# A change to a kernel

A Trainium2 kernel in Tile for eight cores. Each change is traced through the code before it is run; then its result is given, and at the end why.

## The inputs

From the reference program:

~~~python
kernel_name = 'mk_sandwich_d1_jaxref_r8_f4ca7e'
~~~

The reference program's inputs, by name, type and shape, before any split over the cores:

~~~text
L0_attn_x: bfloat16 [8, 512, 128]
L0_attn_w_q: bfloat16 [16, 64, 128]
L0_attn_w_k: bfloat16 [16, 64, 128]
L0_attn_w_v: bfloat16 [16, 64, 128]
L0_attn_w_o: bfloat16 [1024, 128]
L0_ffn_wqkv: bfloat16 [2, 128, 1536]
L0_ffn_q_scale: bfloat16 [2, 64]
L0_ffn_k_scale: bfloat16 [2, 64]
L0_ffn_wo: bfloat16 [2, 512, 128]
L0_ffn_ln_g: bfloat16 [2, 128]
L0_ffn_ln_b: bfloat16 [2, 128]
L0_ffn_w1: bfloat16 [2, 128, 682]
L0_ffn_b1: bfloat16 [2, 682]
L0_ffn_w2: bfloat16 [2, 341, 128]
L0_ffn_b2: bfloat16 [2, 128]
~~~

## The kernel

This version passes the check below. Lines that stand in the diff are not repeated here, as marked.

~~~python
import math
import numpy as np
import ml_dtypes
import concourse.bass as bass
from concourse import mybir
BF = mybir.dt.bfloat16
F32 = mybir.dt.float32
AF = mybir.ActivationFunctionType
OP = mybir.AluOpType
AX = mybir.AxisListType
T = 512
HID = 341
SET_E = "natural_log_exp_and_others"
SET_G = "gelu_and_others"
def input_shard_spec():
    return {"L0_attn_x": (("core_a", "core_b", "hbm"), None, None)}
def _const_mats():
    eye = np.eye(128, dtype=np.float64)
    cen = eye - 1.0 / 128
    cl = cen.copy()
    cl[64:] = 0
    cu = cen.copy()
    cu[:64] = 0
    ones = np.full((128, 128), 1.0 / 128)
    brow = np.zeros((128, 128))
    brow[0] = 1
    brow[32] = 1
    blk = np.zeros((128, 2))
    blk[:64, 0] = 1
    blk[64:, 1] = 1
    key = np.arange(128)[:, None]
    q = np.arange(64)[None, :]
# ... lines 33 to 42 stand in the diff
    half = np.arange(0, dh, 2, dtype=np.float32)
    inv = (1.0 / 10000.0 ** (half / dh)).astype(np.float32)
    t = np.arange(T, dtype=np.float32)
    fr = t[:, None] * inv[None, :]
    fr = np.concatenate([fr, fr], axis=-1).astype(np.float64)
    base = ((half + 0.4 * dh) / (1.4 * dh)).astype(np.float64)
    power = (t.astype(np.float64) - T // 2) / 32.0
    sc = base[None, :] ** power[:, None]
    sc = np.concatenate([sc, sc], axis=-1)
    sgn = np.where(np.arange(dh) < 32, -1.0, 1.0)
    a = np.stack([np.cos(fr) * sc, np.cos(fr) / sc], axis=1)
    b = np.stack([np.sin(fr) * sc * sgn, np.sin(fr) / sc * sgn], axis=1)
    a = a.reshape(4, 128, 2, 64).transpose(1, 0, 2, 3).reshape(128, 512)
    b = b.reshape(4, 128, 2, 64).transpose(1, 0, 2, 3).reshape(128, 512)
    return np.concatenate([a, b], axis=1).astype(np.float32)
def kernel(tc, ins, outs):
    nc = tc.nc
    PS = bass.MemoryType.PSUM
    x = ins["L0_attn_x"]
    out = outs[0]
    ca, cb = _const_mats()
    ca_d = nc.inline_tensor(ca, name="const_a")
    cb_d = nc.inline_tensor(cb, name="const_b")
    rope_d = nc.inline_tensor(_rope_tables(), name="const_rope")
# ... lines 67 to 77 stand in the diff
            ld = nc.scalar.preload_act_table_set(table)
            for i in phase["insts"]:
                tc.add_manual_dep(ld.ins, i.ins.name, nosync, reason="table order")
            phase["load"], phase["insts"] = ld, []
        def act(o, i, f, **kw):
            r = nc.scalar.activation(o, i, f, **kw)
            if phase["load"] is not None:
                tc.add_manual_dep(r.ins, phase["load"].ins.name, nosync, reason="table order")
            phase["insts"].append(r)
            return r
        def M(name="psm"):
            return psM.tile([128, 512], F32, name=name, tag="M")
        xT = cst.tile([128, T], BF, name="xT")
        wT = [cst.tile([128, 1024], BF, name=f"w{i}T") for i in range(3)]
        cat = cst.tile([128, ca_d.shape[1]], BF, name="cat")
        cbt = cst.tile([128, cb_d.shape[1]], BF, name="cbt")
        rope = cst.tile([128, 2, 4, 2, 64], F32, name="rope")
        nc.scalar.dma_start(out=cat[:], in_=ca_d[:, :])
        nc.sync.dma_start_transpose(out=xT[:].unsqueeze(1), in_=x[0])
        for wt, nm in zip(wT, ("L0_attn_w_q", "L0_attn_w_k", "L0_attn_w_v")):
            nc.sync.dma_start_transpose(out=wt[:].unsqueeze(1), in_=ins[nm][:, :, :].flatten_outer_dims())
        new_phase(SET_E)
        eye = cat[:, 0:128]
        cen = cat[:, 128:256]
        ones = cat[:, 256:384]
        blk = cat[:, 384:386]
# ... lines 104 to 118 stand in the diff
        b1z = cst.tile([128, 2, 6, 128], BF, name="b1z")
        V1 = cst.tile([128, 4, 16, 65], BF, name="V1")
# ... lines 121 to 173 stand in the diff
        xn = cst.tile([128, T], BF, name="xn")
        QT = cst.tile([128, 8, T], BF, name="QT")
        KT = cst.tile([128, 8, T], BF, name="KT")
        OT = cst.tile([128, 8, T], BF, name="OT")
# ... lines 178 to 183 stand in the diff
            dps = M("xps")
# ... lines 185 to 257 stand in the diff
                    for j in range(2):
                        for par in range(2):
                            hl = 2 * j + par
                            nc.tensor.matmul(
                                O[:, hl * 65:hl * 65 + 65],
                                lhsT=P[:, par, bi, j, :],
                                rhs=V1[:, kb, 4 * qd + hl, :],
# ... lines 265 to 293 stand in the diff
                o = 32 * hf
                s2 = qk_s[:, l, :, 32 - o:64 - o].unsqueeze(1).to_broadcast([128, 4, 2, 32])
                nc.gpsimd.tensor_tensor(tabB[:, l, :, :, o:o + 32], rope[:, 1, :, :, o:o + 32], s2, OP.mult)
        def prep_ffn(l):
            if l == 0:
                nc.vector.tensor_copy(vecf[:], vecs[:])
            for ag in range(2):
                dst = w1g[:, l, 3 * ag:3 * ag + 3].rearrange("p a b -> p (a b)")[:, 0:HID]
                nc.gpsimd.tensor_scalar(dst, w1[:, l, ag * HID:(ag + 1) * HID], vecf[:, 0, l:l + 1], None, OP.mult)
                bps = M("b1ps")
                nc.tensor.matmul(bps[0:1, 0:HID], lhsT=vecs[:, 1, l:l + 1], rhs=w1[:, l, ag * HID:(ag + 1) * HID], start=True, stop=True)
                full = wk.tile([1, HID], F32, name="b1full")
                nc.vector.tensor_tensor(full[:], bps[0:1, 0:HID], b1r[:, l, ag * HID:(ag + 1) * HID], OP.add)
# ... lines 307 to 320 stand in the diff
            ap = M("aps")
            for p in range(8):
                nc.tensor.matmul(ap[:, :n], lhsT=wo1c[:, p, :], rhs=OT[:, p, cs], start=(p == 0), stop=(p == 7))
            rs = ln_rs(ap[:, :n], n)
# ... lines 325 to 421 stand in the diff
                p = M("gp")
                for ci in range(3):
                    s = slice(ci * 128, (ci + 1) * 128)
                    nc.tensor.matmul(p[:, s], lhsT=b1z[:, l, 3 * ag + ci], rhs=brow, start=True, stop=False)
                    nc.tensor.matmul(p[:, s], lhsT=w1g[:, l, 3 * ag + ci], rhs=hn[:], start=False, stop=True)
# ... lines 427 to 494 stand in the diff
~~~

## The check

Each version is built for the chip and then run in the instruction-level simulator with its race detector on. The run must end, and the outputs must be finite and agree with the reference within bounds. A version can fail by a data race, a semaphore race, a deadlock, NaN or inf, wrong values, a read of memory that it has not written, or a refusal by the build. The simulator fills memory that was never written with NaN and refuses most reads of bytes that still belong to an earlier tile. Tile gives a tile its slot at its first write; tiles of one tag take their slots in the order in which the code first writes them, while other ready work may be reordered; a deadlock over slots is found when the kernel is built. The race detector takes semaphore waits and drains, with what follows from them, as order. Queue order serves between TensorE's matmuls and transposes, except in the row-tile case below; on another engine it does not order a compute instruction's write after an earlier compute instruction's read, whatever the distance. It also counts as data races, when nothing orders them, two engines on one PSUM bank and 32-partition quadrant, reads included; two matmuls from different row tiles of one tiling mode into one bank and quadrant; and two Pool instructions in which different Q7 cores both read or both write the same 16 partitions, the cores being counted from each operand's start partition. A wait on an engine's compute instruction covers its earlier compute instructions. Most reads of SBUF or PSUM bytes last written under another tensor's name are refused, padding included.

## Change 1, to the kernel above

~~~diff
--- before.py
+++ after.py
@@ -33,10 +33,14 @@
     ok = (key - q >= 0) & (key - q <= 64)
     m = np.where(ok, 0.0, -1e30)
     m_first = np.where(ok & (key >= 64), 0.0, -1e30)
-    std = np.concatenate([m, m] * 2, axis=1)
-    first = np.concatenate([m_first, m] * 2, axis=1)
+    std = np.concatenate([m, m] * 4, axis=1)
+    first = np.concatenate([m_first, m] * 4, axis=1)
+    el = eye.copy()
+    el[64:] = 0
+    eu = eye.copy()
+    eu[:64] = 0
     a = np.concatenate([eye, cen, ones, blk], axis=1)
-    b = np.concatenate([cl, cu, brow, std, first], axis=1)
+    b = np.concatenate([cl, cu, brow, std, first, el, eu], axis=1)
     return a.astype(ml_dtypes.bfloat16), b.astype(ml_dtypes.bfloat16)
 def _rope_tables():
     dh = 64
@@ -67,11 +71,9 @@
     nosync = mybir.DependencyInfo(mybir.DependencyClass.NoSync, mybir.DependencyReason.DATA)
     with (
         tc.tile_pool(name="cst", bufs=1) as cst,
-        tc.tile_pool(name="wk", bufs=3) as wk,
+        tc.tile_pool(name="wk", bufs=4) as wk,
         tc.tile_pool(name="pp", bufs=6) as pp,
-        tc.tile_pool(name="psS", bufs=2, space=PS) as psS,
-        tc.tile_pool(name="psO", bufs=1, space=PS) as psO,
-        tc.tile_pool(name="psM", bufs=3, space=PS) as psM,
+        tc.tile_pool(name="psM", bufs=8, space=PS) as psM,
     ):
         phase = {"load": None, "insts": []}
         def new_phase(table):
@@ -104,15 +106,16 @@
         cen_l = cbt[:, 0:128]
         cen_u = cbt[:, 128:256]
         brow = cbt[:, 256:384]
-        m_std = cbt[:, 384:640]
-        m_first = cbt[:, 640:896]
+        m_std = cbt[:, 384:896]
+        m_first = cbt[:, 896:1408]
+        eye_l = cbt[:, 1408:1536]
+        eye_u = cbt[:, 1536:1664]
         wqkv = cst.tile([128, 2, 1536], BF, name="wqkv")
         qk_s = cst.tile([128, 2, 2, 64], BF, name="qk_s")
         wo1 = cst.tile([128, 8, 128], BF, name="wo1")
-        woz = cst.tile([128, 2, 2, 4, 128], BF, name="woz")
+        wo = cst.tile([128, 2, 4, 128], BF, name="wo")
         w1 = cst.tile([128, 2, 2 * HID], BF, name="w1")
-        w2z = cst.tile([128, 2, 2, 3, 128], BF, name="w2z")
-        w2f = cst.tile([128, 3, 128], BF, name="w2f")
+        w2 = cst.tile([128, 2, 3, 128], BF, name="w2")
         b1r = cst.tile([1, 2, 2 * HID], BF, name="b1r")
         vecs = cst.tile([128, 3, 2], BF, name="vecs")
         w1g = cst.tile([128, 2, 6, 128], BF, name="w1g")
@@ -121,53 +124,44 @@
         VO = cst.tile([128, 2, 4, 8, 65], BF, name="VO")
         VE = cst.tile([128, 2, 4, 8, 65], BF, name="VE")
         QK = cst.tile([128, 2, 8, 64 + T], BF, name="QK")
-        OTL = cst.tile([128, 2, 4, T + 2], BF, name="OTL")
-        UT = cst.tile([128, 2, 3, T + 2], BF, name="UT")
-        XS0 = cst.tile([128, T + 1], BF, name="XS0")
+        OTL = cst.tile([128, 2, 4, T], BF, name="OTL")
+        UT = cst.tile([128, 2, 3, T], BF, name="UT")
+        XS = [cst.tile([128, T + 1], BF, name=f"XS{i}") for i in range(4)]
         eps = cst.tile([128, 1], F32, name="eps")
         lnb = cst.tile([128, 1], F32, name="lnb")
         nc.vector.memset(eps[:], 1e-5)
+        mhalf = cst.tile([128, 2], F32, name="mhalf")
+        nc.vector.memset(mhalf[:], -0.5)
         nc.vector.memset(lnb[:], 0.5 * 17 * math.log(2.0))
         nc.gpsimd.memset(V1[:, :, :, 64:65], 1.0)
-        nc.gpsimd.memset(woz[:, :, 0, :, 64:128], 0.0)
-        nc.gpsimd.memset(woz[:, :, 1, :, 0:64], 0.0)
-        nc.gpsimd.memset(w2z[:], 0.0)
-        nc.gpsimd.memset(w2f[:, 2], 0.0)
-        nc.vector.memset(XS0[:], 0.0)
+        nc.gpsimd.memset(w2[64:128, :, 2], 0.0)
+        for t_ in XS:
+            nc.vector.memset(t_[64:128, 0:1], 0.0)
         nc.vector.memset(b1z[:], 0.0)
-        nc.vector.memset(w1g[:], 0.0)
+        nc.vector.memset(w1g[:, :, 2:6:3, 85:128], 0.0)
         sp = nc.sync.dma_start
+        sp(out=wo1[:], in_=ins["L0_attn_w_o"][:, :].rearrange("(k p) d -> p k d", p=128))
         sp(out=wqkv[:, 0], in_=ins["L0_ffn_wqkv"][0])
-        sp(out=wo1[:], in_=ins["L0_attn_w_o"][:, :].rearrange("(k p) d -> p k d", p=128))
         sp(out=cbt[:], in_=cb_d[:, :])
         sp(out=rope[:].rearrange("p a b c d -> p (a b c d)"), in_=rope_d[:, :])
         for i, nm in enumerate(("L0_ffn_q_scale", "L0_ffn_k_scale")):
             sp(out=qk_s[:, :, i, :], in_=ins[nm][:, :].partition_broadcast(128))
-        with nc.allow_non_contiguous_dma(reason="small vectors and half rows"):
+        with nc.allow_non_contiguous_dma(reason="small vectors"):
+            sp(out=wo[:], in_=ins["L0_ffn_wo"][:, :, :].rearrange("l (k p) d -> p l k d", p=128))
+            for i, nm in enumerate(("L0_ffn_ln_g", "L0_ffn_ln_b", "L0_ffn_b2")):
+                sp(out=vecs[:, i, :], in_=ins[nm][:, :].rearrange("l p -> p l"), allow_slow_non_contiguous=True)
+            sp(out=w1[:], in_=ins["L0_ffn_w1"][:, :, :].rearrange("l c n -> c l n"))
+            sp(out=b1r[:], in_=ins["L0_ffn_b1"][:, :].unsqueeze(0))
             for l in range(2):
-                if l == 1:
-                    sp(out=wqkv[:, 1], in_=ins["L0_ffn_wqkv"][1])
-                for h in range(2):
-                    c = slice(64 * h, 64 * h + 64)
-                    sp(out=woz[:, l, h, :, c], in_=ins["L0_ffn_wo"][l].rearrange("(k p) d -> p k d", p=128)[:, :, c])
-                if l == 0:
-                    for i, nm in enumerate(("L0_ffn_ln_g", "L0_ffn_ln_b", "L0_ffn_b2")):
-                        sp(out=vecs[:, i, :], in_=ins[nm][:, :].rearrange("l p -> p l"), allow_slow_non_contiguous=True)
-                    sp(out=w1[:], in_=ins["L0_ffn_w1"][:, :, :].rearrange("l c n -> c l n"))
-                    sp(out=b1r[:], in_=ins["L0_ffn_b1"][:, :].unsqueeze(0))
-                    for h in range(2):
-                        c = slice(64 * h, 64 * h + 64)
-                        sp(out=w2z[:, l, h, 0:2, c], in_=ins["L0_ffn_w2"][l][0:256].rearrange("(k p) d -> p k d", p=128)[:, :, c])
-                        sp(out=w2z[:85, l, h, 2, c], in_=ins["L0_ffn_w2"][l][256:341][:, c])
-                else:
-                    sp(out=w2f[:, 0:2], in_=ins["L0_ffn_w2"][l][0:256].rearrange("(k p) d -> p k d", p=128))
-                    sp(out=w2f[:85, 2], in_=ins["L0_ffn_w2"][l][256:341])
+                sp(out=w2[:, l, 0:2], in_=ins["L0_ffn_w2"][l][0:256].rearrange("(k p) d -> p k d", p=128))
+            sp(out=w2[:85, :, 2], in_=ins["L0_ffn_w2"][:, 256:341].rearrange("l p d -> p l d"))
+            sp(out=wqkv[:, 1], in_=ins["L0_ffn_wqkv"][1])
         def ln_rs(dps, n):
             sq = wk.tile([128, 256], BF, name="lnsq")
             nc.scalar.activation(sq[:, :n], dps, AF.Square)
             vps = M("varps")
             nc.tensor.matmul(vps[:, :n], lhsT=ones, rhs=sq[:, :n], start=True, stop=True)
-            rs = wk.tile([128, 256], F32, name="lnrs", bufs=4)
+            rs = wk.tile([128, 256], F32, name="lnrs")
             act(rs[:, :n], vps[:, :n], AF.Ln, bias=eps[:])
             act(rs[:, :n], rs[:, :n], AF.Exp, scale=-0.5)
             return rs
@@ -178,6 +172,16 @@
         RL = cst.tile([128, 16 + 16, 4], F32, name="RL")
         x1 = cst.tile([128, T], BF, name="x1")
         x1n = cst.tile([128, 4, 128], BF, name="x1n")
+        vecf = cst.tile([128, 3, 2], F32, name="vecf")
+        wo1c = cst.tile([128, 8, 128], BF, name="wo1c")
+        wsum = cst.tile([128, 8], F32, name="wsum")
+        tabA = cst.tile([128, 2, 4, 2, 64], BF, name="tabA")
+        tabB = cst.tile([128, 2, 4, 2, 64], BF, name="tabB")
+        w2c = cst.tile([128, 3, 128], BF, name="w2c")
+        w2s = cst.tile([128, 3], F32, name="w2s")
+        mine = cst.tile([128, 4, 128], BF, name="mine")
+        every = [cst.tile([128, 8, 256], BF, name=f"every{h}") for h in range(2)]
+        st = {"proj": [0, 0], "att": [0] * 4, "step": [0] * 4, "prep": 0}
         def project(h):
             c0 = 256 * h
             cs = slice(c0, c0 + 256)
@@ -185,73 +189,77 @@
             nc.tensor.matmul(dps[:, :256], lhsT=cen, rhs=xT[:, cs], start=True, stop=True)
             rs = ln_rs(dps[:, :256], 256)
             nc.vector.tensor_tensor(xn[:, cs], dps[:, :256], rs[:, :256], OP.mult)
-            k = 0
-            def qk(qd):
-                nonlocal k
+            yield
+            k = h
+            for qd in range(4):
                 for dst, w in ((QT, wT[0]), (KT, wT[1])):
                     ps = M("qkps")
                     p3 = ps[:].rearrange("p (a t) -> p a t", a=2)
                     for i in range(2):
                         p = 2 * qd + i
                         nc.tensor.matmul(p3[:, i, :], lhsT=w[:, p * 128:(p + 1) * 128], rhs=xn[:, cs], start=True, stop=True)
+                    k += 1
                     if k % 2 == 0 and h == 0:
                         nc.scalar.activation(dst[:, 2 * qd:2 * qd + 2, cs], p3, AF.Copy)
                     else:
                         nc.vector.tensor_copy(dst[:, 2 * qd:2 * qd + 2, cs], p3)
-                    k += 1
-            def v(c, i):
-                nonlocal k
-                ps = M("vps")
-                nc.tensor.matmul(ps[:], lhsT=xn[:, c * 128:(c + 1) * 128], rhs=wT[2][:, i * 512:(i + 1) * 512], start=True, stop=True)
-                src = ps[:].rearrange("p (b d) -> p b d", d=64)
-                if k % 2 == 0 and h == 0:
-                    nc.scalar.activation(V1[:, c, 8 * i:8 * i + 8, 0:64], src, AF.Copy)
-                else:
-                    nc.vector.tensor_copy(V1[:, c, 8 * i:8 * i + 8, 0:64], src)
-                k += 1
-            for qd in range(4):
-                qk(qd)
-                v(2 * h + qd % 2, qd // 2)
-        def norm_O(O, idx):
+                if qd % 2 == 0:
+                    i = qd // 2
+                    for c in (2 * h, 2 * h + 1):
+                        ps = M("vps")
+                        nc.tensor.matmul(ps[:], lhsT=xn[:, c * 128:(c + 1) * 128], rhs=wT[2][:, i * 512:(i + 1) * 512], start=True, stop=True)
+                        src = ps[:].rearrange("p (b d) -> p b d", d=64)
+                        if c == 0:
+                            nc.scalar.activation(V1[:, c, 8 * i:8 * i + 8, 0:64], src, AF.Copy)
+                        else:
+                            nc.vector.tensor_copy(V1[:, c, 8 * i:8 * i + 8, 0:64], src)
+                st["proj"][h] = qd + 1
+                yield
+        def norm_O(O, idx, on):
             o3 = O[:, 0:260].rearrange("p (b d) -> p b d", d=65)
             rl = RL[:, idx, :]
             nc.vector.reciprocal(rl.unsqueeze(2), o3[:, :, 64:65])
-            on = wk.tile([128, 256], BF, name="on", bufs=4)
             nc.vector.tensor_tensor(
-                on[:].rearrange("p (b d) -> p b d", d=64), o3[:, :, 0:64],
+                on.rearrange("p (b d) -> p b d", d=64), o3[:, :, 0:64],
                 rl.unsqueeze(2).to_broadcast([128, 4, 64]), OP.mult,
             )
-            tp = psM.tile([128, 2, 128], BF, name="otps", tag="M")
-            for i in range(2):
+        def transposed(on, n):
+            tp = psM.tile([128, n, 128], BF, name="otps", tag="M")
+            for i in range(n):
                 nc.tensor.transpose(tp[:, i, :], on[:, i * 128:(i + 1) * 128], eye)
             return tp
-        def attn1(c):
-            cs = slice(c * 128, (c + 1) * 128)
-            for qd in range(4):
+        quads = [(c, qd) for c in range(4) for qd in range(4)]
+        def attn_lane():
+            while quads:
+                c, qd = quads.pop(0)
+                while st["proj"][0] <= qd or (c >= 2 and st["proj"][1] <= qd):
+                    yield
+                cs = slice(c * 128, (c + 1) * 128)
                 blocks = list(range(c, -1, -1))
                 groups = [blocks[i:i + 2] for i in range(0, len(blocks), 2)]
                 Ps = []
                 for g in groups:
-                    S = psS.tile([128, 2, 512], F32, name="S", tag="S")
+                    S = [M("Se"), M("So")]
                     n = len(g)
                     for bi, kb in enumerate(g):
                         for j in range(2):
                             for par in range(2):
                                 r0 = par * 64
                                 nc.tensor.matmul(
-                                    S[:, par, (bi * 2 + j) * 128:(bi * 2 + j + 1) * 128],
+                                    S[par][:, (bi * 2 + j) * 128:(bi * 2 + j + 1) * 128],
                                     lhsT=KT[r0:r0 + 64, 2 * qd + j, kb * 128:(kb + 1) * 128],
                                     rhs=QT[r0:r0 + 64, 2 * qd + j, cs],
                                     start=True, stop=True,
                                 )
                     P = pp.tile([128, 2, 2, 2, 128], BF, name="P")
-                    act(P[:, :, 0:n].rearrange("p a b j q -> p a (b j q)"), S[:, :, 0:n * 256], AF.Exp, scale=0.125)
-                    if g[0] == c:
-                        for par in range(2):
+                    for par in range(2):
+                        act(P[:, par, 0:n].rearrange("p b j q -> p (b j q)"), S[par][:, 0:n * 256], AF.Exp, scale=0.125)
+                        if g[0] == c:
                             pv = P[:, par, 0]
                             nc.gpsimd.affine_select(pv, pv, pattern=[[0, 2], [1, 128]], compare_op=OP.is_ge, fill=0.0, base=0, channel_multiplier=-1)
                     Ps.append((g, P))
-                O = psO.tile([128, 512], F32, name="O", tag="O")
+                    yield
+                O = M("O")
                 order = [(kb, bi, P) for g, P in Ps for bi, kb in enumerate(g)]
                 order = order[1:] + order[:1]
                 for ki, (kb, bi, P) in enumerate(order):
@@ -265,29 +273,13 @@
                                 start=(ki == 0 and hl == 0), stop=(ki == len(order) - 1),
                                 skip_group_check=True,
                             )
-                tp = norm_O(O, 4 * c + qd)
+                on = wk.tile([128, 256], BF, name="on")
+                norm_O(O, 4 * c + qd, on[:])
+                yield
+                tp = transposed(on, 2)
                 nc.vector.tensor_copy(OT[:, 2 * qd:2 * qd + 2, cs], tp[:])
-        project(0)
-        attn1(0)
-        attn1(1)
-        project(1)
-        vecf = cst.tile([128, 3, 2], F32, name="vecf")
-        wo1c = cst.tile([128, 8, 128], BF, name="wo1c")
-        wsum = cst.tile([128, 8], F32, name="wsum")
-        tabA = cst.tile([128, 2, 4, 2, 64], BF, name="tabA")
-        tabB = cst.tile([128, 2, 4, 2, 64], BF, name="tabB")
-        w2c = cst.tile([128, 3, 128], BF, name="w2c")
-        w2s = cst.tile([128, 3], F32, name="w2s")
-        def prep0():
-            nc.vector.tensor_reduce(wsum[:], wo1[:], AX.X, OP.add)
-            nc.vector.tensor_scalar(wsum[:], wsum[:], 1.0 / 128, None, OP.mult)
-            nc.vector.tensor_tensor(wo1c[:], wo1[:], wsum[:].unsqueeze(2).to_broadcast([128, 8, 128]), OP.subtract)
-            nc.gpsimd.memset(VO[:, :, :, :, 64:65], 1.0)
-            nc.gpsimd.memset(VE[0:64, :, 0], 0.0)
-            nc.gpsimd.memset(QK[:, :, :, 0:64], 0.0)
-            for t_ in (OTL, UT):
-                nc.gpsimd.memset(t_[:, :, :, 0:1], 0.0)
-                nc.gpsimd.memset(t_[:, :, :, T + 1:T + 2], 0.0)
+                st["att"][c] += 1
+                yield
         def prep_tab(l):
             nc.gpsimd.tensor_tensor(tabA[:, l], rope[:, 0], qk_s[:, l].unsqueeze(1).to_broadcast([128, 4, 2, 64]), OP.mult)
             for hf in range(2):
@@ -307,14 +299,44 @@
                 bz = b1z[:, l, 3 * ag:3 * ag + 3].rearrange("p a b -> p (a b)")
                 nc.vector.tensor_copy(bz[0:1, 0:HID], full[:])
                 nc.vector.tensor_tensor(bz[32:33, 0:HID], full[:], bz[0:1, 0:HID], OP.subtract)
-        def prep_w2c():
-            nc.vector.tensor_reduce(w2s[:], w2f[:], AX.X, OP.add)
+                yield
+        def prep():
+            while st["proj"][1] < 1:
+                yield
+            nc.gpsimd.memset(VO[:, :, :, :, 64:65], 1.0)
+            nc.gpsimd.memset(VE[0:64, :, 0], 0.0)
+            nc.gpsimd.memset(QK[:, :, :, 0:64], 0.0)
+            nc.vector.tensor_reduce(wsum[:], wo1[:], AX.X, OP.add)
+            nc.vector.tensor_scalar(wsum[:], wsum[:], 1.0 / 128, None, OP.mult)
+            yield
+            nc.gpsimd.tensor_tensor(wo1c[:], wo1[:], wsum[:].unsqueeze(2).to_broadcast([128, 8, 128]), OP.subtract)
+            prep_tab(0)
+            while st["att"][2] < 2:
+                yield
+            yield from prep_ffn(0)
+            st["prep"] = 1
+            yield from prep_ffn(1)
+            prep_tab(1)
+            st["prep"] = 2
+            nc.vector.tensor_reduce(w2s[:], w2[:, 1], AX.X, OP.add)
             nc.vector.tensor_scalar(w2s[:], w2s[:], 1.0 / 128, None, OP.mult)
-            nc.vector.tensor_tensor(w2c[:], w2f[:], w2s[:].unsqueeze(2).to_broadcast([128, 3, 128]), OP.subtract)
-        prep0()
-        prep_tab(0)
-        attn1(2)
-        attn1(3)
+            yield
+            nc.gpsimd.tensor_tensor(w2c[:], w2[:, 1], w2s[:].unsqueeze(2).to_broadcast([128, 3, 128]), OP.subtract)
+            yield
+            for u in range(4):
+                while st["step"][u] < 4:
+                    yield
+                x1p = psM.tile([128, 128], BF, name="x1p", tag="M")
+                h, j = divmod(u, 2)
+                while st["step"][2 * h + 1] < 4:
+                    yield
+                nc.tensor.transpose(x1p[:], x1[:, 256 * h + j:256 * h + 256:2], eye)
+                nc.vector.tensor_copy(x1n[:, u], x1p[:])
+                yield
+        def skew(dst, u, f):
+            for hp in range(2):
+                r = slice(64 * hp, 64 * hp + 64)
+                f(dst[r, u * 128 + hp:u * 128 + hp + 128], r)
         def resid1(u):
             cs = slice(u * 128, (u + 1) * 128)
             n = 128
@@ -325,97 +347,113 @@
             t1 = wk.tile([128, 128], BF, name="t1")
             nc.vector.tensor_tensor(t1[:], ap[:, :n], rs[:, :n], OP.mult)
             nc.vector.tensor_tensor(x1[:, cs], t1[:], xT[:, cs], OP.add)
+            yield
             dps = M("dps")
             nc.tensor.matmul(dps[:, :n], lhsT=cen, rhs=x1[:, cs], start=True, stop=True)
             rs = ln_rs(dps[:, :n], n)
-            for hp in range(2):
-                r = slice(64 * hp, 64 * hp + 64)
-                nc.vector.tensor_tensor(XS0[r, u * 128 + hp:u * 128 + hp + n], dps[r, :n], rs[r, :n], OP.mult)
-        def local_attn(l, u, XS, XA):
-            cs = slice(u * 128, (u + 1) * 128)
+            skew(XS[0], u, lambda o, r: nc.vector.tensor_tensor(o, dps[r, :n], rs[r, :n], OP.mult))
+            yield
+        def local_attn(l, u, X, XA):
+            c0 = u * 128
+            cs = slice(c0, c0 + 128)
+            SQ = wk.tile([128, 8, 128], BF, name="SQ")
+            for i in range(2):
+                sqp = M("sqp")
+                for b in range(4):
+                    col = i * 512 + b * 128
+                    nc.tensor.matmul(sqp[:, b * 128:(b + 1) * 128], lhsT=wqkv[:, l, col:col + 128], rhs=X[:, cs], start=True, stop=True)
+                nc.scalar.activation(SQ[:, 4 * i:4 * i + 4].rearrange("p a t -> p (a t)"), sqp[:], AF.Square)
+            yield
             vp = M("vp")
-            nc.tensor.matmul(vp[:], lhsT=XS[:, cs], rhs=wqkv[:, l, 1024:1536], start=True, stop=True)
+            nc.tensor.matmul(vp[:], lhsT=X[:, cs], rhs=wqkv[:, l, 1024:1536], start=True, stop=True)
+            ssp = M("ssp")
+            for b in range(8):
+                nc.tensor.matmul(ssp[:, 2 * b:2 * b + 2], lhsT=SQ[:, b, :], rhs=blk, start=True, stop=True)
+            rn = wk.tile([128, 16], F32, name="rn")
+            nc.vector.tensor_scalar(rn[:], ssp[:, 0:16], 1e-24, None, OP.max)
+            act(rn[:], rn[:], AF.Ln, scale=float(2 ** 17))
+            act(rn[:], rn[:], AF.Exp, scale=-0.5, bias=lnb[:])
             nc.scalar.activation(VO[:, l, u, :, 0:64], vp[:].rearrange("p (h d) -> p h d", d=64), AF.Copy)
             nc.sync.dma_start(out=VE[64:128, l, u], in_=VO[0:64, l, u])
             if u < 3:
                 nc.sync.dma_start(out=VE[0:64, l, u + 1], in_=VO[64:128, l, u])
-            for hh in range(2):
-                sqp = M("sqp")
-                for b in range(4):
-                    col = (b // 2) * 512 + (2 * hh + b % 2) * 128
-                    nc.tensor.matmul(sqp[:, b * 128:(b + 1) * 128], lhsT=wqkv[:, l, col:col + 128], rhs=XS[:, cs], start=True, stop=True)
-                SQ = wk.tile([128, 4, 128], BF, name="SQ")
-                nc.scalar.activation(SQ[:].rearrange("p a t -> p (a t)"), sqp[:], AF.Square)
+            yield
+            ms = []
+            for i in range(2):
                 qp = M("qp")
-                for i in range(2):
-                    nc.tensor.matmul(qp[:, i * 256:(i + 1) * 256], lhsT=XS[:, cs], rhs=wqkv[:, l, i * 512 + hh * 256:i * 512 + hh * 256 + 256], start=True, stop=True)
-                for b in range(4):
-                    nc.tensor.matmul(sqp[:, 2 * b:2 * b + 2], lhsT=SQ[:, b, :], rhs=blk, start=True, stop=True)
-                rn = wk.tile([128, 8], F32, name="rn", bufs=4)
-                nc.vector.tensor_scalar(rn[:], sqp[:, 0:8], 1e-24, None, OP.max)
-                act(rn[:], rn[:], AF.Ln, scale=float(2 ** 17))
-                act(rn[:], rn[:], AF.Exp, scale=-0.5, bias=lnb[:])
+                nc.tensor.matmul(qp[:], lhsT=X[:, cs], rhs=wqkv[:, l, i * 512:(i + 1) * 512], start=True, stop=True)
                 qn = wk.tile([128, 8, 64], BF, name="qn")
-                nc.vector.tensor_tensor(qn[:], qp[:].rearrange("p (a d) -> p a d", d=64), rn[:].unsqueeze(2).to_broadcast([128, 8, 64]), OP.mult)
-                q4 = qn[:].rearrange("p (a h) d -> p a h d", a=2)
-                m1 = wk.tile([128, 2, 4, 64], BF, name="m1")
-                m2 = wk.tile([128, 2, 4, 64], BF, name="m2")
-                nc.vector.tensor_tensor(m1[:], q4, tabA[:, l, u].unsqueeze(2).to_broadcast([128, 2, 4, 64]), OP.mult)
+                nc.vector.tensor_tensor(qn[:], qp[:].rearrange("p (a d) -> p a d", d=64), rn[:, 8 * i:8 * i + 8].unsqueeze(2).to_broadcast([128, 8, 64]), OP.mult)
+                m1 = wk.tile([128, 8, 64], BF, name="m1")
+                m2 = wk.tile([128, 8, 64], BF, name="m2")
+                nc.vector.tensor_tensor(m1[:], qn[:], tabA[:, l, u, i].unsqueeze(1).to_broadcast([128, 8, 64]), OP.mult)
                 for hf in range(2):
                     o = 32 * hf
-                    nc.vector.tensor_tensor(m2[:, :, :, o:o + 32], q4[:, :, :, 32 - o:64 - o], tabB[:, l, u, :, o:o + 32].unsqueeze(2).to_broadcast([128, 2, 4, 32]), OP.mult)
+                    nc.vector.tensor_tensor(m2[:, :, o:o + 32], qn[:, :, 32 - o:64 - o], tabB[:, l, u, i, o:o + 32].unsqueeze(1).to_broadcast([128, 8, 32]), OP.mult)
+                ms.append((m1, m2))
+                if i == 0:
+                    yield
+            yield
+            for i in range(2):
                 tp = M("tp")
-                m1f = m1[:].rearrange("p a h d -> p (a h d)")
-                m2f = m2[:].rearrange("p a h d -> p (a h d)")
+                m1f = ms[i][0][:].rearrange("p h d -> p (h d)")
+                m2f = ms[i][1][:].rearrange("p h d -> p (h d)")
                 for b in range(4):
                     s = slice(b * 128, (b + 1) * 128)
                     nc.tensor.matmul(tp[:, s], lhsT=m1f[:, s], rhs=eye, start=True, stop=False)
                     nc.tensor.matmul(tp[:, s], lhsT=m2f[:, s], rhs=eye, start=False, stop=True)
-                nc.scalar.activation(QK[:, l, 4 * hh:4 * hh + 4, 64 + u * 128:64 + (u + 1) * 128], tp[:].rearrange("p (b t) -> p b t", b=4), AF.Copy)
-                S = psS.tile([128, 2, 512], F32, name="SL", tag="S")
-                for par in range(2):
-                    nc.tensor.matmul(S[:, par, 0:256], lhsT=eye, rhs=(m_first if u == 0 else m_std), start=True, stop=False, skip_group_check=True)
-                for j in range(2):
-                    for w in range(2):
-                        for par in range(2):
-                            r0 = par * 64
-                            q0 = u * 128 + w * 64
-                            nc.tensor.matmul(
-                                S[:, par, (j * 2 + w) * 64:(j * 2 + w + 1) * 64],
-                                lhsT=QK[r0:r0 + 64, l, 4 * hh + 2 + j, q0:q0 + 128],
-                                rhs=QK[r0:r0 + 64, l, 4 * hh + j, 64 + q0:128 + q0],
-                                start=False, stop=True, skip_group_check=True,
-                            )
-                P = pp.tile([128, 2, 2, 2, 64], BF, name="PL", bufs=4)
-                act(P[:].rearrange("p a j w q -> p a (j w q)"), S[:, :, 0:256], AF.Exp, scale=8.0)
-                O = psO.tile([128, 512], F32, name="OL", tag="O")
+                nc.scalar.activation(QK[:, l, 4 * i:4 * i + 4, 64 + c0:64 + c0 + 128], tp[:].rearrange("p (b t) -> p b t", b=4), AF.Copy)
+            yield
+            P = pp.tile([128, 2, 4, 2, 64], BF, name="PL", bufs=3)
+            S = [M("Se"), M("So")]
+            for par in range(2):
+                nc.tensor.matmul(S[par][:], lhsT=eye, rhs=(m_first if u == 0 else m_std), start=True, stop=False, skip_group_check=True)
+            for j in range(4):
+                for w in range(2):
+                    for par in range(2):
+                        r0 = par * 64
+                        q0 = c0 + w * 64
+                        nc.tensor.matmul(
+                            S[par][:, (j * 2 + w) * 64:(j * 2 + w + 1) * 64],
+                            lhsT=QK[r0:r0 + 64, l, 4 + j, q0:q0 + 128],
+                            rhs=QK[r0:r0 + 64, l, j, 64 + q0:128 + q0],
+                            start=False, stop=True, skip_group_check=True,
+                        )
+            for par in range(2):
+                act(P[:, par].rearrange("p j w q -> p (j w q)"), S[par][:], AF.Exp, scale=8.0)
+            yield
+            on = wk.tile([128, 512], BF, name="onl")
+            for hh in range(2):
+                O = M("OL")
                 for w in (1, 0):
                     for j in range(2):
                         for par in range(2):
                             hl = 2 * j + par
                             nc.tensor.matmul(
                                 O[w * 64:(w + 1) * 64, hl * 65:hl * 65 + 65],
-                                lhsT=P[:, par, j, w, :],
+                                lhsT=P[:, par, 2 * hh + j, w, :],
                                 rhs=(VO if w else VE)[:, l, u, 4 * hh + hl, :],
                                 start=(hl == 0), stop=True, skip_group_check=True,
                             )
-                t4 = norm_O(O, 16 + 8 * l + 2 * u + hh)
-                nc.vector.tensor_copy(OTL[:, l, 2 * hh:2 * hh + 2, 1 + u * 128:1 + (u + 1) * 128], t4[:])
-            c0, n = u * 128, 128 + (u == 3)
+                norm_O(O, 16 + 8 * l + 2 * u + hh, on[:, hh * 256:(hh + 1) * 256])
+            yield
+            t4 = transposed(on, 4)
+            nc.vector.tensor_copy(OTL[:, l, :, cs], t4[:])
+            yield
             yp = M("yp")
-            nc.tensor.matmul(yp[:, :n], lhsT=eye, rhs=XS[:, c0:c0 + n], start=True, stop=False)
+            n = 128
+            nc.tensor.matmul(yp[:, :n], lhsT=eye_l, rhs=X[:, cs], start=True, stop=False)
+            nc.tensor.matmul(yp[:, :n], lhsT=eye_u, rhs=X[:, c0 + 1:c0 + 129], start=False, stop=False)
             for p in range(4):
-                for hp in range(2):
-                    nc.tensor.matmul(yp[:, :n], lhsT=woz[:, l, hp, p, :], rhs=OTL[:, l, p, 1 - hp + c0:1 - hp + c0 + n], start=False, stop=(p == 3 and hp == 1))
-            nc.vector.tensor_copy(XA[:, c0:c0 + n], yp[:, :n])
-        def ffn_norm(l, u, XA):
+                nc.tensor.matmul(yp[:, :n], lhsT=wo[:, l, p, :], rhs=OTL[:, l, p, cs], start=False, stop=(p == 3))
+            skew(XA, u, lambda o, r: nc.vector.tensor_copy(o, yp[r, :n]))
+            yield
+        def ffn_norm(l, u, XA, hn):
             cs = slice(u * 128, (u + 1) * 128)
             dps = M("fps")
             nc.tensor.matmul(dps[:, :128], lhsT=cen, rhs=XA[:, cs], start=True, stop=True)
             rs = ln_rs(dps[:, :128], 128)
-            hn = wk.tile([128, 128], BF, name="hn", bufs=4)
             nc.vector.tensor_tensor(hn[:], dps[:, :128], rs[:, :128], OP.mult)
-            return hn
         def ffn_gate(l, u, hn):
             ps = []
             for ag in (1, 0):
@@ -427,68 +465,100 @@
                 ps.append(p)
             g = wk.tile([128, 384], BF, name="g")
             act(g[:], ps[0][:, 0:384], AF.Gelu)
-            nc.vector.tensor_tensor(UT[:, l, :, 1 + u * 128:1 + (u + 1) * 128], ps[1][:, 0:384].rearrange("p (a t) -> p a t", a=3), g[:].rearrange("p (a t) -> p a t", a=3), OP.mult)
+            nc.vector.tensor_tensor(UT[:, l, :, u * 128:(u + 1) * 128], ps[1][:, 0:384].rearrange("p (a t) -> p a t", a=3), g[:].rearrange("p (a t) -> p a t", a=3), OP.mult)
         def ffn_out(u, XA, XN):
-            c0, n = u * 128, 128 + (u == 3)
+            c0, n = u * 128, 128
+            cs = slice(c0, c0 + 128)
             yp = M("y2")
-            nc.tensor.matmul(yp[:, :n], lhsT=eye, rhs=XA[:, c0:c0 + n], start=True, stop=False)
+            nc.tensor.matmul(yp[:, :n], lhsT=eye_l, rhs=XA[:, cs], start=True, stop=False)
+            nc.tensor.matmul(yp[:, :n], lhsT=eye_u, rhs=XA[:, c0 + 1:c0 + 129], start=False, stop=False)
             for ci in range(3):
-                for hp in range(2):
-                    nc.tensor.matmul(yp[:, :n], lhsT=w2z[:, 0, hp, ci, :], rhs=UT[:, 0, ci, 1 - hp + c0:1 - hp + c0 + n], start=False, stop=(ci == 2 and hp == 1))
-            nc.vector.tensor_scalar(XN[:, c0:c0 + n], yp[:, :n], vecf[:, 2, 0:1], None, OP.add)
-            if u == 0:
-                nc.vector.memset(XN[64:128, 0:1], 0.0)
-        XA0 = cst.tile([128, T + 1], BF, name="XA0")
-        XN0 = cst.tile([128, T + 1], BF, name="XN0")
-        XA1 = cst.tile([128, T + 1], BF, name="XA1")
+                nc.tensor.matmul(yp[:, :n], lhsT=w2[:, 0, ci, :], rhs=UT[:, 0, ci, cs], start=False, stop=(ci == 2))
+            skew(XN, u, lambda o, r: nc.vector.tensor_scalar(o, yp[r, :n], vecf[r, 2, 0:1], None, OP.add))
         XB = cst.tile([128, T + 1], BF, name="XB")
-        for u in range(4):
-            resid1(u)
-            local_attn(0, u, XS0, XA0)
-        prep_ffn(0)
-        prep_ffn(1)
-        prep_tab(1)
-        prep_w2c()
-        hns = [ffn_norm(0, u, XA0) for u in range(4)]
-        for u in range(4):
-            x1p = psM.tile([128, 128], BF, name="x1p", tag="M")
-            nc.tensor.transpose(x1p[:], x1[:, u * 128:(u + 1) * 128], eye)
-            nc.vector.tensor_copy(x1n[:, u], x1p[:])
-        new_phase(SET_G)
-        for u in range(4):
-            ffn_gate(0, u, hns[u])
-            ffn_out(u, XA0, XN0)
-        new_phase(SET_E)
-        hns = []
-        for u in range(4):
-            local_attn(1, u, XN0, XA1)
-            hns.append(ffn_norm(1, u, XA1))
-            c0, n = u * 128, 128 + (u == 3)
-            nc.gpsimd.tensor_scalar(XB[:, c0:c0 + n], XA1[:, c0:c0 + n], vecf[:, 2, 1:2], None, OP.add)
-        new_phase(SET_G)
-        for u in range(4):
-            ffn_gate(1, u, hns[u])
-        new_phase(SET_E)
-        mine = cst.tile([128, 4, 128], BF, name="mine")
-        every = cst.tile([128, 8, 512], BF, name="every")
-        for u in range(4):
+        hns = {}
+        def gates(l, h):
+            new_phase(SET_G)
+            for u in (2 * h, 2 * h + 1):
+                ffn_gate(l, u, hns[l, u])
+            if (l, h) != (1, 1):
+                new_phase(SET_E)
+        def final(h):
             fp = M("fp")
-            c0 = u * 128
-            nc.tensor.matmul(fp[:, :128], lhsT=XB[:, c0:c0 + 128], rhs=cen_l, start=True, stop=False)
-            nc.tensor.matmul(fp[:, :128], lhsT=XB[:, c0 + 1:c0 + 129], rhs=cen_u, start=False, stop=False)
-            for ci in range(3):
-                nc.tensor.matmul(fp[:, :128], lhsT=UT[:, 1, ci, 1 + c0:129 + c0], rhs=w2c[:, ci, :], start=False, stop=(ci == 2))
-            scr = wk.tile([128, 128], BF, name="scr")
-            var = wk.tile([128, 1], F32, name="fvar", bufs=4)
-            nc.scalar.activation(scr[:], fp[:, :128], AF.Square, accum_out=var[:])
-            act(var[:], var[:], AF.Ln, scale=1.0 / 128, bias=eps[:])
-            act(var[:], var[:], AF.Exp, scale=-0.5)
-            nc.vector.scalar_tensor_tensor(mine[:, u, :], fp[:, :128], var[:], x1n[:, u, :], OP.mult, OP.add)
-        with tc.collective(replica_groups=[list(range(8))], shared_outs=[every[:]], sems=1) as cc:
-            (recv,) = cc.sems
-            cc.remote_dma_broadcast_einops(every[:], mine[:].rearrange("p j d -> p (j d)"), remote_sem=recv, repeat="R p f -> S p R f")
-            cc.wait_inc(recv, 16, acquire=[every[:]])
-        e4 = every[:].rearrange("p r (u d) -> p r u d", u=4)
-        o4 = out[:, :, :].rearrange("r (u p) d -> p r u d", p=128)
-        for r in range(8):
-            (nc.sync if r % 2 else nc.scalar).dma_start(out=o4[:, r], in_=e4[:, r])
+            b0 = 256 * h
+            var = wk.tile([128, 2], F32, name="fvar")
+            for j in range(2):
+                s = slice(j * 128, (j + 1) * 128)
+                nc.tensor.matmul(fp[:, s], lhsT=XB[:, b0 + j:b0 + 256:2], rhs=cen_l, start=True, stop=False)
+                nc.tensor.matmul(fp[:, s], lhsT=XB[:, b0 + 1 + j:b0 + 257:2], rhs=cen_u, start=False, stop=False)
+                for ci in range(3):
+                    nc.tensor.matmul(fp[:, s], lhsT=UT[:, 1, ci, b0 + j:b0 + 256:2], rhs=w2c[:, ci, :], start=False, stop=(ci == 2))
+                scr = wk.tile([128, 128], BF, name="scr")
+                nc.scalar.activation(scr[:], fp[:, s], AF.Square, accum_out=var[:, j:j + 1])
+            nc.gpsimd.tensor_scalar(var[:], var[:], 1.0 / 128, 1e-5, OP.mult, OP.add)
+            nc.gpsimd.tensor_tensor(var[:], var[:], mhalf[:], OP.pow)
+            for j in range(2):
+                s = slice(j * 128, (j + 1) * 128)
+                nc.vector.scalar_tensor_tensor(mine[:, 2 * h + j, :], fp[:, s], var[:, j:j + 1], x1n[:, 2 * h + j, :], OP.mult, OP.add)
+        def tile_lane(u):
+            while st["att"][u] < 4:
+                yield
+            yield from resid1(u)
+            for l in range(2):
+                X, XA = XS[2 * l], XS[2 * l + 1]
+                yield from local_attn(l, u, X, XA)
+                while st["prep"] < l + 1:
+                    yield
+                hn = wk.tile([128, 128], BF, name="hn", bufs=8)
+                hns[l, u] = hn
+                ffn_norm(l, u, XA, hn)
+                if l == 1:
+                    skew(XB, u, lambda o, r: nc.gpsimd.tensor_scalar(o, XA[r, u * 128 + r.start // 64:u * 128 + r.start // 64 + 128], vecf[r, 2, 1:2], None, OP.add))
+                ready.add((l, u))
+                yield
+                while (l, u // 2) not in gated:
+                    yield True
+                if l == 0:
+                    ffn_out(u, XA, XS[2])
+                yield
+        ready, gated = set(), set()
+        def gate_lane():
+            for l, h in ((0, 0), (0, 1), (1, 0), (1, 1)):
+                while not {(l, 2 * h), (l, 2 * h + 1)} <= ready:
+                    yield
+                gates(l, h)
+                gated.add((l, h))
+                yield
+        def run(lanes):
+            live = list(lanes)
+            rounds = 0
+            while live:
+                rounds += 1
+                assert rounds < 2000, st
+                for g in list(live):
+                    try:
+                        next(g)
+                    except StopIteration:
+                        live.remove(g)
+        def counted(u):
+            g = tile_lane(u)
+            while True:
+                if u and st["step"][u - 1] <= st["step"][u]:
+                    yield
+                    continue
+                before = st["att"][u]
+                try:
+                    r = next(g)
+                except StopIteration:
+                    st["step"][u] = 10 ** 6
+                    return
+                if before == 4 and not r:
+                    st["step"][u] += 1
+                yield
+        run([project(0), attn_lane(), attn_lane(), project(1), counted(0), counted(1), counted(2), counted(3), gate_lane(), prep()])
+        with tc.collective(replica_groups=[list(range(8))], shared_outs=[e[:] for e in every], sems=2) as cc:
+            for h in range(2):
+                final(h)
+                cc.remote_dma_broadcast_einops(every[h][:], mine[:, 2 * h:2 * h + 2].rearrange("p j d -> p (j d)"), remote_sem=cc.sems[h], repeat="R p f -> S p R f")
+                cc.wait_inc(cc.sems[h], 16, acquire=[every[h][:]])
+                nc.sync.dma_start(out=out[:, 256 * h:256 * h + 256, :].rearrange("r (p j) d -> p r (j d)", j=2), in_=every[h][:])
~~~

### Trace

1. The diff, hunk by hunk.
 - `_const_mats`: `std` and `first` widen to 512 columns; `el` and `eu` are added; `cbt` becomes 1664 columns wide.
 - Pools: `wk` goes to 4 bufs; `psS` and `psO` go; `psM` holds 8 banks under tag "M".
 - Slices: `m_std`, `m_first`, `eye_l`, `eye_u`. Weights: `wo` and `w2` replace `woz`, `w2z`, `w2f`.
 - Buffers: `OTL` and `UT` lose their edge columns; `XS` becomes four tiles of [128, 513]; memsets are narrowed; loads are reordered.
 - `ln_rs`, `project`, `norm_O`, attention: `project` and the attention turned into generators, with S split into two "M" tiles.
 - Prep: emitted by a lane; reductions stay on Vector, two subtracts move to Pool.
 - `skew`, `resid1`, `local_attn`, `ffn_out`: in the last two the shift of rows 64 to 127 moves from the weights to the output write.
 - Tail: `final(h)`, `pow` on Pool, two broadcasts, two semaphores, two output DMAs.

2. Constant slices. The widths of `b` are 128+128+128+512+512+128+128 = 1664. The slices 384:896, 896:1408, 1408:1536 and 1536:1664 fit exactly. Row 64 and up of `el` are zero; rows 0 to 63 of `eu` are zero.

3. PSUM space. `psM` has 8 slots of one 2 KiB bank, and every "M" tile is at most 512 fp32. That is the 8 banks per partition the Trainium skill gives in its PSUM page. Two attention lanes write S and O, and O is read by `norm_O` before the next yield, so an "M" tile seldom crosses a yield. S is consumed by the two `act` calls in the same step. No tile waits for a later lane there.

4. SBUF slots held over yields. Can `m1` with 4 slots run short? A lane writes `m1` for i=0, yields, writes i=1, yields, then both are read by the `tp` matmuls. With lanes one step apart, the live count is at most 3 or 4. `PL` has 3 slots and lives from one step to the next. Lanes 0 and 1 released together by `gated` could hold 2 `PL` and 4 `m1`, which fits. No shortage is demonstrated.

5. Weight tails. `w2[64:128, :, 2]` is zeroed, then rows 0 to 84 are loaded, so rows 85 to 127 are zero and all are written. `w1g[:, :, 2:6:3, 85:128]` covers blocks 2 and 5, columns 85 to 127; `prep_ffn` writes 341 = 256 + 85 columns per half. Together they cover the tile.

6. `VE[0:64, :, 0]`, the QK edge and the VO ones column are set in `prep`, emitted when `proj[1]` is at least 1. A tile lane needs `att[u]` to be 4. Chunk 0 needs `proj[0]` to reach 4, and `project(1)` runs alongside in the same rounds, so `prep` emits them before the attention for chunk 0 has finished all four quads and passed on through `resid1`. `wo1c` follows one yield later, by the same timing. That closes.

7. Now `XS`. The old line was `nc.vector.memset(XS0[:], 0.0)`; the new one is `nc.vector.memset(t_[64:128, 0:1], 0.0)` for each of four tiles. The writer is `skew`, `f(dst[r, u * 128 + hp:u * 128 + hp + 128], r)`.
 - u=0: rows 0..63 get columns 0..127; rows 64..127 get columns 1..128.
 - u=1: rows 0..63 get 128..255; rows 64..127 get 129..256.
 - u=3: rows 0..63 get 384..511; rows 64..127 get 385..512.
 The union leaves out rows 0..63 of column 512. The memset fills only rows 64..127 of column 0. Each tile is 513 columns wide, so that half column has no writer.

8. Who reads column 512? In `local_attn`: `nc.tensor.matmul(yp[:, :n], lhsT=eye_u, rhs=X[:, c0 + 1:c0 + 129], ...)`. For u=0 that is columns 1 to 128 and for u=1 129 to 256. Rows 0..63 of column 128 come from lane 1, which writes `XS[0]` in `resid1`; lane 0 reaches its `yp` some steps later, so that depends on the lanes' spacing. For u=3, c0 = 384 and the read is columns 385 to 512, all 128 partitions. Rows 0..63 of column 512 are read and never written, on any schedule.

9. Does the zero half of `eye_u` close it? A matmul sums over all 128 rows. The weight on rows 0..63 is 0, but the memory there is filled with NaN, and 0 times NaN is NaN. So column 127 of `yp` for u=3 is NaN in all 128 output rows. `skew(XA, ...)` copies it to `XS[1][0:64, 511]` and `XS[1][64:128, 512]`. `ffn_norm` reads column 511 of `XA`, and `cen` spreads it over that token.

10. Is there a second place? `XB` gets no memset. Its `skew` writes rows 0..63 of 0..511 and rows 64..127 of 1..512. `final(0)`, j=0, reads `XB[:, 0:256:2]` including rows 64..127 of column 0; `final(1)`, j=1, reads `XB[:, 258:512:2]`-like `b0 + 1 + j:b0 + 257:2` = 258:513:2, ending at column 512. Both half columns are unwritten and meet zero rows of `cen_l` and `cen_u`. In the earlier version `XB` was copied over all 513 columns.

11. `ffn_out` repeats the pattern with `XA[:, 385:513]`; `XS[1]` has the same gap.

12. The tail. Pool `pow` on SBUF operands and two semaphores, each waited for 16 by its own broadcast, show no shared wait. Whether Pool takes `pow` the Trainium skill does not say.

13. Weighing. No deadlock, race or space fault was traced. The unwritten half columns of `XS` and `XB` are certain on every schedule. They belong to tiles of their own in a one-buffer pool, so they hold the NaN fill rather than an earlier tile's bytes, and the read is not one of the refused kind. The forecast is that NaN appears first in `yp` and reaches the outputs; a report as an unwritten read is the nearest alternative.

Verdict before the run: it produces NaN or inf (chance of passing: 6 in 100).

### Result

The version read memory that it had not written, or went out of bounds.

~~~text
concourse.bass_interp.WorkerFailure: Worker process crashed during simulation: 1 (exit code 1), 2 (exit code 1), 3 (exit code 1), 4 (exit code 1), 5 (exit code 1), 6 (exit code 1), 7 (exit code 1), 8 (exit code 1)
Worker 1 raised RuntimeError: Attempt to read data for sbuf tensor XS1_136 (id: 30) accessed memory that's partially uninitialized
(The other workers' errors are in this exception's `raised`, and on stderr.)
~~~

## Trying a fix

Steps 7 and 11 found this: `XS1` in the message is `XS[1]`, which `ffn_out` reads through `XA[:, c0 + 1:c0 + 129]`. No column is printed; besides 512, column 256 is exposed while lane 2 lags. Rows under zero weights need finite data; step 10 adds `XB`.

~~~diff
--- before.py
+++ after.py
@@ -137,5 +137,5 @@
         nc.gpsimd.memset(w2[64:128, :, 2], 0.0)
         for t_ in XS:
-            nc.vector.memset(t_[64:128, 0:1], 0.0)
+            nc.vector.memset(t_[:], 0.0)
         nc.vector.memset(b1z[:], 0.0)
         nc.vector.memset(w1g[:, :, 2:6:3, 85:128], 0.0)
@@ -477,4 +477,5 @@
             skew(XN, u, lambda o, r: nc.vector.tensor_scalar(o, yp[r, :n], vecf[r, 2, 0:1], None, OP.add))
         XB = cst.tile([128, T + 1], BF, name="XB")
+        nc.vector.memset(XB[:], 0.0)
         hns = {}
         def gates(l, h):
~~~

Five complete memsets precede every lane, so each half column holds zero or a later finite value, and zero weights cancel either. Tile orders the later writes after the reads, and no tile or space is added. Left over are faults that the first one hid: Pool `pow`, the Pool writes to `XB` from partition 64, and the two-semaphore tail. These are the main doubt. Chance of passing: 77 in 100.

The patched version passed the check.

The try's "Steps 7 and 11 found this" holds only for the gap at column 512; neither step named column 256, where by the code the read was refused. The run confirms that written half columns in `XS` and `XB` are enough; it tests neither hunk alone, and the patched version was not run on a chip. The patch cures the fault: the rows under zero weights now hold written data. It gives up the narrowed memset of `XS`. Rows 0..63 of columns 128, 256, 384 and 512, besides the old column 0 memset, would cover `XS` by the code.

## Why change 1 failed

The rule that decides comes from the check: every byte that a matmul reads as an operand must have been written by then, also where its weight is zero. Before the change, the complete memset of `XS0` and copies that reached the last column protected column 512, and `ffn_out` for u=1 read only columns 128 to 255.

The refused read fits `ffn_out` for u=1, columns 129 to 256. Rows 0..63 of column 256 come only from lane 2's `skew(XA, ...)`. `gates(0, 0)` waits only for lanes 0 and 1, while lane 2 still needs its own steps up to `skew(XA, ...)`. For u=0 and u=2 the gate awaits the writer.

The read for u=3 cannot be the first: its data derive from a matmul that reads column 512 of `XS[0]`, which has the same gap and would have been refused earlier.

On a chip, finite leftovers would contribute 0 and a leftover NaN would spread.

The trace in hindsight. The forecast missed the form of failure, though it blamed the right memset and named an unwritten read as the nearest alternative. Step 7 rightly found that `skew` never writes rows 0..63 of column 512, but by the code the first refused read was at column 256, which lane 2 writes later.

Step 13 is false: "the read is not one of the refused kind". The read itself was refused. Its "NaN appears first in `yp`", which step 9 also assumes, is false too; the simulator stops at such a read, so no NaN is computed from it.

Step 8 saw that cross-lane columns depend "on the lanes' spacing" but followed only column 512 to its end. Step 11 checked only `XA[:, 385:513]` and missed u=1, column 256, in `XS[1]`.

Step 10's gap in `XB` is real by the code, though no run showed it alone; the patched version closes it with its own memset. Step 4's slot counts were a guess, but its conclusion held: a deadlock over slots is found when the kernel is built, and this version was built and reached the simulator. The doubts of the try's forecast about `pow`, the Pool writes to `XB` and the tail did not come true in the check.

To carry over. When a whole-tile memset is narrowed and lanes write the tile in shifted pieces, list for each full-partition read which lane writes every half column and whether it is emitted earlier; a zero matmul weight does not excuse an unwritten operand.
